# A change to a kernel

A Trainium2 kernel in Tile for eight cores. Each change is traced through the code before it is run; then its result is given, and at the end why.

## The reference

~~~python
import numpy as np
import jax
import jax.numpy as jnp
def _softmax(x, axis=-1):
    return jax.nn.softmax(x, axis=axis)
def _gelu(x):
    return jax.nn.gelu(x, approximate=True)
def _silu(x):
    return jax.nn.silu(x)
def _sigmoid(x):
    return jax.nn.sigmoid(x)
def _layernorm(x, axis=-1, eps=1e-05):
    m = jnp.mean(x, axis=axis, keepdims=True)
    v = jnp.var(x, axis=axis, keepdims=True)
    return (x - m) / jnp.sqrt(v + eps)
def _scatter_add(tgt, idx, src, axis=0):
    return tgt.at[idx].add(src)
def _segment_sum(src, seg, n):
    return jax.ops.segment_sum(src, seg, n)
kernel_name = 'mk_seq_preln_d1_jaxref_r8_9956cf'
def setup_float32(seed: int=0):
    np.random.seed(seed)
    _w = jnp.asarray
    def _L0_attn_setup():
        import jax, jax.numpy as jnp
        import numpy as np
        NUM_HEADS = 16
        EPS = 1e-06
        def _split_heads(t, h):
            b, s, d = t.shape
            return t.reshape(b, s, h, d // h).transpose(0, 2, 1, 3)
        key = jax.random.key(0)
        ks = jax.random.split(key, 6)
        b, s, d = (4, 512, 128)
        scale = 1.0 / np.sqrt(d)
        return {'x': jax.random.normal(ks[0], (b, s, d), dtype=jnp.float32), 'wq': jax.random.normal(ks[1], (d, d), dtype=jnp.float32) * scale, 'wk': jax.random.normal(ks[2], (d, d), dtype=jnp.float32) * scale, 'wv': jax.random.normal(ks[3], (d, d), dtype=jnp.float32) * scale, 'wo': jax.random.normal(ks[4], (d, d), dtype=jnp.float32) * scale, 'bo': jnp.zeros((d,), dtype=jnp.float32)}
    _L0_attn_in = _L0_attn_setup()
    def _L0_ffn_setup():
        import jax, jax.numpy as jnp
        import numpy as np
        D_MODEL = 128
        N_EXPERTS = 16
        TOP_K = 2
        EXPERT_DIM = 128
        SHARED_DIM = 256
        B, T = (2, 128)
        key = jax.random.key(0)
        ks = jax.random.split(key, 7)
        std = 0.02
        return {'x': jax.random.normal(ks[0], (B, T, D_MODEL), dtype=jnp.float32), 'router_w': jax.random.normal(ks[1], (N_EXPERTS, D_MODEL), dtype=jnp.float32) * std, 'gate_up_w': jax.random.normal(ks[2], (N_EXPERTS, D_MODEL, 2 * EXPERT_DIM), dtype=jnp.float32) * std, 'down_w': jax.random.normal(ks[3], (N_EXPERTS, EXPERT_DIM, D_MODEL), dtype=jnp.float32) * std, 'shared_gate_w': jax.random.normal(ks[4], (SHARED_DIM, D_MODEL), dtype=jnp.float32) * std, 'shared_up_w': jax.random.normal(ks[5], (SHARED_DIM, D_MODEL), dtype=jnp.float32) * std, 'shared_down_w': jax.random.normal(ks[6], (D_MODEL, SHARED_DIM), dtype=jnp.float32) * std}
    _L0_ffn_in = _L0_ffn_setup()
    _d = {'L0_attn_x': _L0_attn_in['x'], 'L0_attn_wq': _L0_attn_in['wq'], 'L0_attn_wk': _L0_attn_in['wk'], 'L0_attn_wv': _L0_attn_in['wv'], 'L0_attn_wo': _L0_attn_in['wo'], 'L0_attn_bo': _L0_attn_in['bo'], 'L0_ffn_router_w': _L0_ffn_in['router_w'], 'L0_ffn_gate_up_w': _L0_ffn_in['gate_up_w'], 'L0_ffn_down_w': _L0_ffn_in['down_w'], 'L0_ffn_shared_gate_w': _L0_ffn_in['shared_gate_w'], 'L0_ffn_shared_up_w': _L0_ffn_in['shared_up_w'], 'L0_ffn_shared_down_w': _L0_ffn_in['shared_down_w']}
    _x0 = _d['L0_attn_x']
    _d['L0_attn_x'] = jax.random.normal(jax.random.fold_in(jax.random.key(0), 1), (16, 256, 128), dtype=_x0.dtype)
    del _x0
    return _d
def reference_float32(L0_attn_x, L0_attn_wq, L0_attn_wk, L0_attn_wv, L0_attn_wo, L0_attn_bo, L0_ffn_router_w, L0_ffn_gate_up_w, L0_ffn_down_w, L0_ffn_shared_gate_w, L0_ffn_shared_up_w, L0_ffn_shared_down_w):
    def _L0_attn_ref(x, wq, wk, wv, wo, bo):
        import jax, jax.numpy as jnp
        import numpy as np
        NUM_HEADS = 16
        EPS = 1e-06
        def _split_heads(t, h):
            b, s, d = t.shape
            return t.reshape(b, s, h, d // h).transpose(0, 2, 1, 3)
        h = NUM_HEADS
        q = _split_heads(x @ wq.T, h)
        k = _split_heads(x @ wk.T, h)
        v = _split_heads(x @ wv.T, h)
        qf = jax.nn.elu(q) + 1.0
        kf = jax.nn.elu(k) + 1.0
        k_sum = jnp.sum(kf, axis=-2)
        denom = jnp.sum(qf * k_sum[:, :, None, :], axis=-1, keepdims=True) + EPS
        kv = jnp.einsum('bhsd,bhse->bhde', kf, v)
        q_kv = jnp.einsum('bhsd,bhde->bhse', qf, kv)
        out = q_kv / denom
        b, _, s, dh = out.shape
        out = out.transpose(0, 2, 1, 3).reshape(b, s, h * dh)
        return out @ wo.T + bo
    def _L0_ffn_ref(x, router_w, gate_up_w, down_w, shared_gate_w, shared_up_w, shared_down_w):
        import jax, jax.numpy as jnp
        import numpy as np
        D_MODEL = 128
        N_EXPERTS = 16
        TOP_K = 2
        EXPERT_DIM = 128
        SHARED_DIM = 256
        B, T = (2, 128)
        Bb, Tt, C = x.shape
        N = Bb * Tt
        E = gate_up_w.shape[0]
        logits = jnp.einsum('btc,ec->bte', x, router_w)
        top_vals, top_idx = jax.lax.top_k(logits, TOP_K)
        gates = jax.nn.sigmoid(top_vals)
        xf = x.reshape(N, C)
        sel = top_idx.reshape(N, TOP_K)
        gw = gates.reshape(N, TOP_K)
        w_full = jnp.zeros((N, E), dtype=x.dtype).at[jnp.arange(N)[:, None], sel].add(gw)
        gu = jnp.einsum('nc,ech->neh', xf, gate_up_w)
        gate, up = jnp.split(gu, 2, axis=-1)
        h = jax.nn.silu(gate) * up
        out_all = jnp.einsum('neh,ehc->nec', h, down_w)
        moe = jnp.einsum('ne,nec->nc', w_full, out_all).reshape(Bb, Tt, C)
        sg = jnp.einsum('btc,sc->bts', x, shared_gate_w)
        su = jnp.einsum('btc,sc->bts', x, shared_up_w)
        shared = jnp.einsum('bts,cs->btc', jax.nn.silu(sg) * su, shared_down_w)
        return moe + shared
    x = L0_attn_x
    x = x + _L0_attn_ref(_layernorm(x, axis=-1), L0_attn_wq, L0_attn_wk, L0_attn_wv, L0_attn_wo, L0_attn_bo)
    x = x + _L0_ffn_ref(_layernorm(x, axis=-1), L0_ffn_router_w, L0_ffn_gate_up_w, L0_ffn_down_w, L0_ffn_shared_gate_w, L0_ffn_shared_up_w, L0_ffn_shared_down_w)
    return x
_drawn_inputs = setup_float32
def setup_float32(seed=0):
    import zlib
    import numpy as np
    out = dict(_drawn_inputs(seed))
    spreads = {'L0_attn_bo': (0.0, 0.1)}
    factors = {'L0_attn_wq': 3.425,
     'L0_ffn_router_w': 8.0,
     'L0_ffn_gate_up_w': 8.0,
     'L0_ffn_down_w': 8.0,
     'L0_ffn_shared_gate_w': 6.899,
     'L0_ffn_shared_up_w': 6.837,
     'L0_ffn_shared_down_w': 6.81}
    for name, (base, spread) in spreads.items():
        noise = np.random.default_rng([zlib.crc32(name.encode()), seed]).standard_normal(out[name].shape)
        drawn = base * np.exp(spread * noise) if base else spread * noise
        out[name] = jnp.asarray(drawn.astype(out[name].dtype))
    for name, factor in factors.items():
        out[name] = (out[name] * factor).astype(out[name].dtype)
    return out
def setup_inputs():
    return {k: jnp.asarray(v).astype(jnp.bfloat16) for k, v in setup_float32(0).items()}
def reference(**inputs):
    out = reference_float32(**{k: v.astype(jnp.float32) for k, v in inputs.items()})
    return jax.tree.map(lambda v: v.astype(jnp.bfloat16), out)
~~~

## The kernel

This version passes the check below.

~~~python
from concourse import bass, mybir
from concourse.masks import make_identity
BF = mybir.dt.bfloat16
F32 = mybir.dt.float32
AF = mybir.ActivationFunctionType
OP = mybir.AluOpType
E = 16
EPS_LN = 1e-5
EPS_ATTN = 1e-6
def input_shard_spec():
    return {"L0_attn_x": (("core_a", "core_b", "hbm"), None, None)}
def kernel(tc, ins, outs):
    nc = tc.nc
    x = ins["L0_attn_x"]
    out = outs[0]
    V, S, T, G = nc.vector, nc.scalar, nc.tensor, nc.gpsimd
    with (
        tc.sbuf_pool(name="const", bufs=1) as cp,
        tc.sbuf_pool(name="work", bufs=2) as wp,
        tc.sbuf_pool(name="ffn", bufs=3) as fp,
        tc.psum_pool(name="ps", bufs=6) as pp,
        tc.psum_pool(name="acc", bufs=1) as ap_,
        tc.tile_pool(name="dram", bufs=1, space=bass.MemoryType.DRAM) as dp,
    ):
        S.preload_act_table_set("natural_log_exp_and_others")
        xs = [cp.tile([128, 2, 128], BF, name=f"x{b}") for b in range(2)]
        nc.sync.dma_start(out=xs[0][:], in_=x[0].rearrange("(p j) c -> p j c", p=128))
        wa = cp.tile([128, 4, 128], BF, name="wa")
        S.dma_start(out=wa[:, 0, :], in_=ins["L0_attn_wq"][:, :])
        nc.sync.dma_start(out=wa[:, 1, :], in_=ins["L0_attn_wk"][:, :])
        S.dma_start(out=wa[:, 2, :], in_=ins["L0_attn_wv"][:, :])
        nc.sync.dma_start(out=xs[1][:], in_=x[1].rearrange("(p j) c -> p j c", p=128))
        S.dma_start(out=wa[:, 3, :], in_=ins["L0_attn_wo"][:, :])
        bo2 = cp.tile([1, 2, 128], BF, name="bo2")
        rw = cp.tile([E, 128], BF, name="rw")
        nc.sync.dma_start(out=rw[:], in_=ins["L0_ffn_router_w"][:, :])
        for j in range(2):
            nc.sync.dma_start(out=bo2[:, j, :], in_=ins["L0_attn_bo"][:].rearrange("(o c) -> o c", o=1))
        sg = cp.tile([128, 2, 128], BF, name="sg")
        su = cp.tile([128, 2, 128], BF, name="su")
        sd = cp.tile([128, 256], BF, name="sd")
        nc.sync.dma_start(out=sg[:], in_=ins["L0_ffn_shared_gate_w"].rearrange("(t p) c -> p t c", p=128))
        nc.sync.dma_start(out=su[:], in_=ins["L0_ffn_shared_up_w"].rearrange("(t p) c -> p t c", p=128))
        nc.sync.dma_start(out=sd[:], in_=ins["L0_ffn_shared_down_w"][:, :])
        gu = []
        dn = []
        for q in range(4):
            g_ = cp.tile([128, 4, 256], BF, name=f"gu{q}")
            d_ = cp.tile([128, 4, 128], BF, name=f"dn{q}")
            nc.sync.dma_start(out=g_[:], in_=ins["L0_ffn_gate_up_w"][4 * q : 4 * q + 4].rearrange("e c h -> c e h"))
            nc.sync.dma_start(out=d_[:], in_=ins["L0_ffn_down_w"][4 * q : 4 * q + 4].rearrange("e h c -> h e c"))
            gu.append(g_)
            dn.append(d_)
        idb = cp.tile([128, 128], BF, name="idb")
        idf = cp.tile([128, 128], F32, name="idf")
        make_identity(nc, idf[:])
        V.tensor_copy(idb[:], idf[:])
        mask = cp.tile([128, 2, 16, 8], BF, name="mask")
        V.memset(mask[:], 1.0)
        G.affine_select(out=mask[:], in_=mask[:], pattern=[[0, 2], [-8, 16], [0, 8]], base=0,
                        channel_multiplier=1, compare_op=OP.is_ge, fill=0.0)
        G.affine_select(out=mask[:], in_=mask[:], pattern=[[0, 2], [8, 16], [0, 8]], base=7,
                        channel_multiplier=-1, compare_op=OP.is_ge, fill=0.0)
        ones = cp.tile([1, 256], BF, name="ones")
        V.memset(ones[:], 1.0)
        epsb = cp.tile([128, 1], F32, name="epsb")
        V.memset(epsb[:], EPS_LN)
        epsa = cp.tile([128, 1], F32, name="epsa")
        V.memset(epsa[:], EPS_ATTN)
        neg1 = cp.tile([128, 1], F32, name="neg1")
        V.memset(neg1[:], -1.0)
        vext = []
        for b in range(2):
            v_ = cp.tile([128, 2, 256], BF, name=f"vext{b}")
            V.memset(v_[:, :, 128:256], 1.0)
            vext.append(v_)
        def ps(name):
            return pp.tile([128, 512], F32, name=name, tag="ps")
        def psb(name):
            return pp.tile([128, 1024], BF, name=name, tag="ps")
        wt_ps = psb("wt_ps")
        for i in range(4):
            T.transpose(wt_ps[:, 128 * i : 128 * i + 128], wa[:, i, :], idb[:])
        wt = cp.tile([128, 512], BF, name="wt")
        S.copy(wt[:], wt_ps[:, 0:512])
        sw_ps = psb("sw_ps")
        for i in range(2):
            T.transpose(sw_ps[:, 128 * i : 128 * i + 128], sg[:, i, :], idb[:])
            T.transpose(sw_ps[:, 256 + 128 * i : 384 + 128 * i], su[:, i, :], idb[:])
            T.transpose(sw_ps[:, 512 + 128 * i : 640 + 128 * i], sd[:, 128 * i : 128 * i + 128], idb[:])
        T.transpose(sw_ps[:, 768:784], rw[:], idb[0:E, 0:E])
        sw = cp.tile([128, 768], BF, name="sw")
        V.tensor_copy(sw[:], sw_ps[:, 0:768])
        rwt = cp.tile([128, E], F32, name="rwt")
        V.tensor_copy(rwt[:], sw_ps[:, 768:784])
        acc = [ap_.tile([128, 2, 128], F32, name=f"acc{b}") for b in range(2)]
        wdram = [dp.tile([E, 256], BF, name=f"wdram{b}") for b in range(2)]
        xn2T = [cp.tile([128, 256], BF, name=f"xn2T{b}") for b in range(2)]
        wb = [cp.tile([128, E, 256], BF, name=f"wb{b}") for b in range(2)]
        def layernorm(src, dst, pre):
            st = wp.tile([128, 2, 6], F32, name=pre + "st")
            mv = wp.tile([128, 2, 2], F32, name=pre + "mv")
            for j in range(2):
                V.bn_stats(st[:, j, :], src[:, j, :])
            for j in range(2):
                V.bn_aggr(mv[:, j, :], st[:, j, :])
            r = wp.tile([128, 2], F32, name=pre + "r")
            S.activation(r[:], mv[:, :, 1], AF.Ln, bias=epsb[:])
            S.activation(r[:], r[:], AF.Exp, scale=-0.5)
            for j in range(2):
                V.tensor_scalar(dst[:, j, :], src[:, j, :], mv[:, j, 0:1], r[:, j : j + 1], OP.subtract, OP.mult)
        def attention(b):
            xb = xs[b]
            xn = wp.tile([128, 2, 128], BF, name="xn")
            layernorm(xb, xn, "l1")
            tp = psb("tp")
            for j in range(2):
                T.transpose(tp[:, 128 * j : 128 * j + 128], xn[:, j, :], idb[:])
            xnT = wp.tile([128, 256], BF, name="xnT")
            S.copy(xnT[:], tp[:, 0:256])
            qp = ps("qp")
            T.matmul(qp[:, 0:256], ones[:, 0:128], ones[:], start=True, stop=False)
            T.matmul(qp[:, 0:256], wt[:, 0:128], xnT[:], start=False, stop=True)
            kv = ps("kv")
            for j in range(2):
                T.matmul(kv[:, 256 * j : 256 * j + 256], xnT[:, 128 * j : 128 * j + 128], wt[:, 128:384], start=True, stop=True)
            kv3 = kv[:].rearrange("p (j f) -> p j f", j=2)
            ek = wp.tile([128, 2, 128], BF, name="ek")
            eq = wp.tile([128, 256], BF, name="eq")
            k1 = wp.tile([128, 2, 128], BF, name="k1")
            S.activation(ek[:], kv3[:, :, 0:128], AF.Exp)
            V.tensor_scalar(ek[:], ek[:], 1.0, None, OP.min)
            kf = wp.tile([128, 2, 128], BF, name="kf")
            V.scalar_tensor_tensor(kf[:], kv3[:, :, 0:128], 1.0, ek[:], OP.add, OP.max)
            S.copy(vext[b][:, :, 0:128], kv3[:, :, 128:256])
            S.activation(eq[:], qp[:, 0:256], AF.Exp, bias=neg1[:])
            qf = wp.tile([128, 256], BF, name="qf")
            V.scalar_tensor_tensor(qf[:], eq[:], 1.0, qp[:, 0:256], OP.min, OP.max)
            kvs = ps("kvs")
            for j in range(2):
                T.matmul(kvs[:, 0:256], kf[:, j, :], vext[b][:, j, :], start=(j == 0), stop=(j == 1))
            bd = wp.tile([128, 256], BF, name="bd")
            V.tensor_tensor(bd[:], kvs[:, 0:256], mask[:].rearrange("p a h d -> p (a h d)"), OP.mult)
            den = ps("den")
            T.matmul(den[:, 0:256], bd[:, 128:256], qf[:], start=True, stop=True)
            num = ps("num")
            T.matmul(num[:, 0:256], bd[:, 0:128], qf[:], start=True, stop=True)
            ld = wp.tile([128, 256], F32, name="ld")
            S.activation(ld[:], den[:, 0:256], AF.Ln, bias=epsa[:])
            S.activation(ld[:], ld[:], AF.Exp, scale=-1.0)
            at = wp.tile([128, 256], BF, name="at")
            V.tensor_tensor(at[:], num[:, 0:256], ld[:], OP.mult)
            a = acc[b]
            T.matmul(a[:].rearrange("p j c -> p (j c)"), idb[:], xb[:].rearrange("p j c -> p (j c)"), start=True, stop=False, skip_group_check=True)
            T.matmul(a[:].rearrange("p j c -> p (j c)"), ones[:, 0:128], bo2[:].rearrange("p j c -> p (j c)"), start=False, stop=False, skip_group_check=True)
            for j in range(2):
                T.matmul(a[:, j, :], at[:, 128 * j : 128 * j + 128], wt[:, 384:512], start=False, stop=(j == 1), skip_group_check=True)
            xn2 = wp.tile([128, 2, 128], F32, name="xn2")
            layernorm(a, xn2, "l2")
            tp2 = ps("tp2")
            for j in range(2):
                T.transpose(tp2[:, 128 * j : 128 * j + 128], xn2[:, j, :], idf[:])
            xf = wp.tile([128, 256], F32, name="xf")
            V.tensor_copy(xf[:], tp2[:, 0:256])
            S.copy(xn2T[b][:], tp2[:, 0:256])
            lg = ps("lg")
            for j in range(2):
                T.matmul(lg[:, E * j : E * j + E], xf[:, 128 * j : 128 * j + 128], rwt[:], start=True, stop=True)
            sgm = wp.tile([128, 2 * E], F32, name="sgm")
            S.activation(sgm[:], lg[:, 0 : 2 * E], AF.Exp, scale=-1.0)
            m8 = wp.tile([128, 2, 8], F32, name="m8")
            for j in range(2):
                V.max(m8[:, j, :], lg[:, E * j : E * j + E])
            V.tensor_scalar(sgm[:], sgm[:], 1.0, None, OP.add)
            V.reciprocal(sgm[:], sgm[:])
            w = wp.tile([128, 2, E], BF, name="w")
            for j in range(2):
                V.scalar_tensor_tensor(w[:, j, :], lg[:, E * j : E * j + E], m8[:, j, 1:2], sgm[:, E * j : E * j + E], OP.is_ge, OP.mult)
            wtp = psb("wtp")
            for j in range(2):
                T.transpose(wtp[0:E, 128 * j : 128 * j + 128], w[:, j, :], idb[:])
            wT = wp.tile([E, 256], BF, name="wT")
            V.tensor_copy(wT[:], wtp[0:E, 0:256])
            nc.sync.dma_start(out=wdram[b][:], in_=wT[:])
            src = wdram[b][:].rearrange("(o e) t -> o e t", o=1)
            for h in range(4):
                nc.sync.dma_start(out=wb[b][:, 4 * h : 4 * h + 4, :], in_=src[:, 4 * h : 4 * h + 4, :].to_broadcast([128, 4, 256]))
        def ffn_pair(b, gw, uw, dw, urhs):
            g = ps("g")
            u = ps("u")
            for i in range(2):
                T.matmul(g[:, 256 * i : 256 * i + 256], gw[i], xn2T[b][:], start=True, stop=True)
            for i in range(2):
                T.matmul(u[:, 256 * i : 256 * i + 256], uw[i], urhs[i], start=True, stop=True)
            s = fp.tile([128, 512], BF, name="s")
            S.activation(s[:], g[:], AF.Silu)
            h = fp.tile([128, 512], BF, name="h")
            V.tensor_tensor(h[:], u[:], s[:], OP.mult)
            for i in range(2):
                for j in range(2):
                    T.matmul(acc[b][:, j, :], h[:, 256 * i + 128 * j : 256 * i + 128 * j + 128], dw[i], start=False, stop=True, skip_group_check=True)
        def ffn(b):
            ffn_pair(b, [sw[:, 128 * i : 128 * i + 128] for i in range(2)],
                     [sw[:, 256 + 128 * i : 384 + 128 * i] for i in range(2)],
                     [sw[:, 512 + 128 * i : 640 + 128 * i] for i in range(2)],
                     [xn2T[b][:]] * 2)
            for pr in range(8):
                q, e0 = pr // 2, 2 * (pr % 2)
                xw = fp.tile([128, 2, 256], BF, name="xw", bufs=4)
                eng = V if pr % 2 else G
                eng.tensor_tensor(xw[:], xn2T[b][:].rearrange("p (o t) -> p o t", o=1).to_broadcast([128, 2, 256]),
                                  wb[b][:, 2 * pr : 2 * pr + 2, :], OP.mult)
                ffn_pair(b, [gu[q][:, e0 + i, 0:128] for i in range(2)],
                         [gu[q][:, e0 + i, 128:256] for i in range(2)],
                         [dn[q][:, e0 + i, :] for i in range(2)],
                         [xw[:, i, :] for i in range(2)])
        res = [cp.tile([128, 256], BF, name=f"res{b}") for b in range(2)]
        every = [cp.tile([128, 8, 256], BF, name=f"every{b}") for b in range(2)]
        attention(0)
        attention(1)
        with tc.collective(replica_groups=[list(range(8))], shared_outs=[every[0][:], every[1][:]], sems=2) as cc:
            for b in range(2):
                ffn(b)
                S.copy(res[b][:], acc[b][:].rearrange("p j c -> p (j c)"))
                inc = cc.remote_dma_broadcast_einops(every[b][:], res[b][:], remote_sem=cc.sems[b], repeat="R p f -> S p R f")
                cc.wait_inc(cc.sems[b], inc, acquire=[every[b][:]])
                nc.sync.dma_start(
                    out=out.rearrange("(r b) (p j) c -> b p r (j c)", b=2, j=2)[b],
                    in_=every[b][:],
                )
~~~

## The check

Each version is built for the chip and then run in the instruction-level simulator with its race detector on. The run must end, and the outputs must be finite and agree with the reference within bounds. A version can fail by a data race, a semaphore race, a deadlock, NaN or inf, wrong values, a read of memory that it has not written, or a refusal by the build. The simulator fills memory that was never written with NaN and refuses most reads of bytes that still belong to an earlier tile. Tile gives a tile its slot at its first write; tiles of one tag take their slots in the order in which the code first writes them, while other ready work may be reordered; a deadlock over slots is found when the kernel is built.

## Change 1, to the kernel above

~~~diff
--- before.py
+++ after.py
@@ -1,12 +1,14 @@
 from concourse import bass, mybir
-from concourse.masks import make_identity
 BF = mybir.dt.bfloat16
+FH = mybir.dt.float16
 F32 = mybir.dt.float32
 AF = mybir.ActivationFunctionType
 OP = mybir.AluOpType
+ET = mybir.EngineType
 E = 16
 EPS_LN = 1e-5
 EPS_ATTN = 1e-6
+SC = 1.0 / 256.0
 def input_shard_spec():
     return {"L0_attn_x": (("core_a", "core_b", "hbm"), None, None)}
 def kernel(tc, ins, outs):
@@ -17,210 +19,278 @@
     with (
         tc.sbuf_pool(name="const", bufs=1) as cp,
         tc.sbuf_pool(name="work", bufs=2) as wp,
-        tc.sbuf_pool(name="ffn", bufs=3) as fp,
+        tc.sbuf_pool(name="ffn", bufs=4) as fp,
         tc.psum_pool(name="ps", bufs=6) as pp,
         tc.psum_pool(name="acc", bufs=1) as ap_,
         tc.tile_pool(name="dram", bufs=1, space=bass.MemoryType.DRAM) as dp,
     ):
-        S.preload_act_table_set("natural_log_exp_and_others")
-        xs = [cp.tile([128, 2, 128], BF, name=f"x{b}") for b in range(2)]
-        nc.sync.dma_start(out=xs[0][:], in_=x[0].rearrange("(p j) c -> p j c", p=128))
-        wa = cp.tile([128, 4, 128], BF, name="wa")
-        S.dma_start(out=wa[:, 0, :], in_=ins["L0_attn_wq"][:, :])
-        nc.sync.dma_start(out=wa[:, 1, :], in_=ins["L0_attn_wk"][:, :])
-        S.dma_start(out=wa[:, 2, :], in_=ins["L0_attn_wv"][:, :])
-        nc.sync.dma_start(out=xs[1][:], in_=x[1].rearrange("(p j) c -> p j c", p=128))
-        S.dma_start(out=wa[:, 3, :], in_=ins["L0_attn_wo"][:, :])
-        bo2 = cp.tile([1, 2, 128], BF, name="bo2")
-        rw = cp.tile([E, 128], BF, name="rw")
-        nc.sync.dma_start(out=rw[:], in_=ins["L0_ffn_router_w"][:, :])
-        for j in range(2):
-            nc.sync.dma_start(out=bo2[:, j, :], in_=ins["L0_attn_bo"][:].rearrange("(o c) -> o c", o=1))
-        sg = cp.tile([128, 2, 128], BF, name="sg")
-        su = cp.tile([128, 2, 128], BF, name="su")
-        sd = cp.tile([128, 256], BF, name="sd")
-        nc.sync.dma_start(out=sg[:], in_=ins["L0_ffn_shared_gate_w"].rearrange("(t p) c -> p t c", p=128))
-        nc.sync.dma_start(out=su[:], in_=ins["L0_ffn_shared_up_w"].rearrange("(t p) c -> p t c", p=128))
-        nc.sync.dma_start(out=sd[:], in_=ins["L0_ffn_shared_down_w"][:, :])
-        gu = []
-        dn = []
-        for q in range(4):
-            g_ = cp.tile([128, 4, 256], BF, name=f"gu{q}")
-            d_ = cp.tile([128, 4, 128], BF, name=f"dn{q}")
-            nc.sync.dma_start(out=g_[:], in_=ins["L0_ffn_gate_up_w"][4 * q : 4 * q + 4].rearrange("e c h -> c e h"))
-            nc.sync.dma_start(out=d_[:], in_=ins["L0_ffn_down_w"][4 * q : 4 * q + 4].rearrange("e h c -> h e c"))
-            gu.append(g_)
-            dn.append(d_)
-        idb = cp.tile([128, 128], BF, name="idb")
-        idf = cp.tile([128, 128], F32, name="idf")
-        make_identity(nc, idf[:])
-        V.tensor_copy(idb[:], idf[:])
-        mask = cp.tile([128, 2, 16, 8], BF, name="mask")
-        V.memset(mask[:], 1.0)
-        G.affine_select(out=mask[:], in_=mask[:], pattern=[[0, 2], [-8, 16], [0, 8]], base=0,
-                        channel_multiplier=1, compare_op=OP.is_ge, fill=0.0)
-        G.affine_select(out=mask[:], in_=mask[:], pattern=[[0, 2], [8, 16], [0, 8]], base=7,
-                        channel_multiplier=-1, compare_op=OP.is_ge, fill=0.0)
-        ones = cp.tile([1, 256], BF, name="ones")
-        V.memset(ones[:], 1.0)
-        epsb = cp.tile([128, 1], F32, name="epsb")
-        V.memset(epsb[:], EPS_LN)
-        epsa = cp.tile([128, 1], F32, name="epsa")
-        V.memset(epsa[:], EPS_ATTN)
-        neg1 = cp.tile([128, 1], F32, name="neg1")
-        V.memset(neg1[:], -1.0)
-        vext = []
-        for b in range(2):
-            v_ = cp.tile([128, 2, 256], BF, name=f"vext{b}")
-            V.memset(v_[:, :, 128:256], 1.0)
-            vext.append(v_)
-        def ps(name):
-            return pp.tile([128, 512], F32, name=name, tag="ps")
-        def psb(name):
-            return pp.tile([128, 1024], BF, name=name, tag="ps")
-        wt_ps = psb("wt_ps")
-        for i in range(4):
-            T.transpose(wt_ps[:, 128 * i : 128 * i + 128], wa[:, i, :], idb[:])
-        wt = cp.tile([128, 512], BF, name="wt")
-        S.copy(wt[:], wt_ps[:, 0:512])
-        sw_ps = psb("sw_ps")
-        for i in range(2):
-            T.transpose(sw_ps[:, 128 * i : 128 * i + 128], sg[:, i, :], idb[:])
-            T.transpose(sw_ps[:, 256 + 128 * i : 384 + 128 * i], su[:, i, :], idb[:])
-            T.transpose(sw_ps[:, 512 + 128 * i : 640 + 128 * i], sd[:, 128 * i : 128 * i + 128], idb[:])
-        T.transpose(sw_ps[:, 768:784], rw[:], idb[0:E, 0:E])
-        sw = cp.tile([128, 768], BF, name="sw")
-        V.tensor_copy(sw[:], sw_ps[:, 0:768])
-        rwt = cp.tile([128, E], F32, name="rwt")
-        V.tensor_copy(rwt[:], sw_ps[:, 768:784])
-        acc = [ap_.tile([128, 2, 128], F32, name=f"acc{b}") for b in range(2)]
-        wdram = [dp.tile([E, 256], BF, name=f"wdram{b}") for b in range(2)]
-        xn2T = [cp.tile([128, 256], BF, name=f"xn2T{b}") for b in range(2)]
-        wb = [cp.tile([128, E, 256], BF, name=f"wb{b}") for b in range(2)]
-        def layernorm(src, dst, pre):
-            st = wp.tile([128, 2, 6], F32, name=pre + "st")
-            mv = wp.tile([128, 2, 2], F32, name=pre + "mv")
-            for j in range(2):
-                V.bn_stats(st[:, j, :], src[:, j, :])
-            for j in range(2):
-                V.bn_aggr(mv[:, j, :], st[:, j, :])
-            r = wp.tile([128, 2], F32, name=pre + "r")
-            S.activation(r[:], mv[:, :, 1], AF.Ln, bias=epsb[:])
-            S.activation(r[:], r[:], AF.Exp, scale=-0.5)
-            for j in range(2):
-                V.tensor_scalar(dst[:, j, :], src[:, j, :], mv[:, j, 0:1], r[:, j : j + 1], OP.subtract, OP.mult)
-        def attention(b):
-            xb = xs[b]
-            xn = wp.tile([128, 2, 128], BF, name="xn")
-            layernorm(xb, xn, "l1")
-            tp = psb("tp")
-            for j in range(2):
-                T.transpose(tp[:, 128 * j : 128 * j + 128], xn[:, j, :], idb[:])
-            xnT = wp.tile([128, 256], BF, name="xnT")
-            S.copy(xnT[:], tp[:, 0:256])
-            qp = ps("qp")
-            T.matmul(qp[:, 0:256], ones[:, 0:128], ones[:], start=True, stop=False)
-            T.matmul(qp[:, 0:256], wt[:, 0:128], xnT[:], start=False, stop=True)
-            kv = ps("kv")
-            for j in range(2):
-                T.matmul(kv[:, 256 * j : 256 * j + 256], xnT[:, 128 * j : 128 * j + 128], wt[:, 128:384], start=True, stop=True)
-            kv3 = kv[:].rearrange("p (j f) -> p j f", j=2)
-            ek = wp.tile([128, 2, 128], BF, name="ek")
-            eq = wp.tile([128, 256], BF, name="eq")
-            k1 = wp.tile([128, 2, 128], BF, name="k1")
-            S.activation(ek[:], kv3[:, :, 0:128], AF.Exp)
-            V.tensor_scalar(ek[:], ek[:], 1.0, None, OP.min)
-            kf = wp.tile([128, 2, 128], BF, name="kf")
-            V.scalar_tensor_tensor(kf[:], kv3[:, :, 0:128], 1.0, ek[:], OP.add, OP.max)
-            S.copy(vext[b][:, :, 0:128], kv3[:, :, 128:256])
-            S.activation(eq[:], qp[:, 0:256], AF.Exp, bias=neg1[:])
-            qf = wp.tile([128, 256], BF, name="qf")
-            V.scalar_tensor_tensor(qf[:], eq[:], 1.0, qp[:, 0:256], OP.min, OP.max)
-            kvs = ps("kvs")
-            for j in range(2):
-                T.matmul(kvs[:, 0:256], kf[:, j, :], vext[b][:, j, :], start=(j == 0), stop=(j == 1))
-            bd = wp.tile([128, 256], BF, name="bd")
-            V.tensor_tensor(bd[:], kvs[:, 0:256], mask[:].rearrange("p a h d -> p (a h d)"), OP.mult)
-            den = ps("den")
-            T.matmul(den[:, 0:256], bd[:, 128:256], qf[:], start=True, stop=True)
-            num = ps("num")
-            T.matmul(num[:, 0:256], bd[:, 0:128], qf[:], start=True, stop=True)
-            ld = wp.tile([128, 256], F32, name="ld")
-            S.activation(ld[:], den[:, 0:256], AF.Ln, bias=epsa[:])
-            S.activation(ld[:], ld[:], AF.Exp, scale=-1.0)
-            at = wp.tile([128, 256], BF, name="at")
-            V.tensor_tensor(at[:], num[:, 0:256], ld[:], OP.mult)
-            a = acc[b]
-            T.matmul(a[:].rearrange("p j c -> p (j c)"), idb[:], xb[:].rearrange("p j c -> p (j c)"), start=True, stop=False, skip_group_check=True)
-            T.matmul(a[:].rearrange("p j c -> p (j c)"), ones[:, 0:128], bo2[:].rearrange("p j c -> p (j c)"), start=False, stop=False, skip_group_check=True)
-            for j in range(2):
-                T.matmul(a[:, j, :], at[:, 128 * j : 128 * j + 128], wt[:, 384:512], start=False, stop=(j == 1), skip_group_check=True)
-            xn2 = wp.tile([128, 2, 128], F32, name="xn2")
-            layernorm(a, xn2, "l2")
-            tp2 = ps("tp2")
-            for j in range(2):
-                T.transpose(tp2[:, 128 * j : 128 * j + 128], xn2[:, j, :], idf[:])
-            xf = wp.tile([128, 256], F32, name="xf")
-            V.tensor_copy(xf[:], tp2[:, 0:256])
-            S.copy(xn2T[b][:], tp2[:, 0:256])
-            lg = ps("lg")
-            for j in range(2):
-                T.matmul(lg[:, E * j : E * j + E], xf[:, 128 * j : 128 * j + 128], rwt[:], start=True, stop=True)
-            sgm = wp.tile([128, 2 * E], F32, name="sgm")
-            S.activation(sgm[:], lg[:, 0 : 2 * E], AF.Exp, scale=-1.0)
-            m8 = wp.tile([128, 2, 8], F32, name="m8")
-            for j in range(2):
-                V.max(m8[:, j, :], lg[:, E * j : E * j + E])
-            V.tensor_scalar(sgm[:], sgm[:], 1.0, None, OP.add)
-            V.reciprocal(sgm[:], sgm[:])
-            w = wp.tile([128, 2, E], BF, name="w")
-            for j in range(2):
-                V.scalar_tensor_tensor(w[:, j, :], lg[:, E * j : E * j + E], m8[:, j, 1:2], sgm[:, E * j : E * j + E], OP.is_ge, OP.mult)
-            wtp = psb("wtp")
-            for j in range(2):
-                T.transpose(wtp[0:E, 128 * j : 128 * j + 128], w[:, j, :], idb[:])
-            wT = wp.tile([E, 256], BF, name="wT")
-            V.tensor_copy(wT[:], wtp[0:E, 0:256])
-            nc.sync.dma_start(out=wdram[b][:], in_=wT[:])
-            src = wdram[b][:].rearrange("(o e) t -> o e t", o=1)
-            for h in range(4):
-                nc.sync.dma_start(out=wb[b][:, 4 * h : 4 * h + 4, :], in_=src[:, 4 * h : 4 * h + 4, :].to_broadcast([128, 4, 256]))
-        def ffn_pair(b, gw, uw, dw, urhs):
-            g = ps("g")
-            u = ps("u")
-            for i in range(2):
-                T.matmul(g[:, 256 * i : 256 * i + 256], gw[i], xn2T[b][:], start=True, stop=True)
-            for i in range(2):
-                T.matmul(u[:, 256 * i : 256 * i + 256], uw[i], urhs[i], start=True, stop=True)
-            s = fp.tile([128, 512], BF, name="s")
-            S.activation(s[:], g[:], AF.Silu)
-            h = fp.tile([128, 512], BF, name="h")
-            V.tensor_tensor(h[:], u[:], s[:], OP.mult)
-            for i in range(2):
-                for j in range(2):
-                    T.matmul(acc[b][:, j, :], h[:, 256 * i + 128 * j : 256 * i + 128 * j + 128], dw[i], start=False, stop=True, skip_group_check=True)
-        def ffn(b):
-            ffn_pair(b, [sw[:, 128 * i : 128 * i + 128] for i in range(2)],
-                     [sw[:, 256 + 128 * i : 384 + 128 * i] for i in range(2)],
-                     [sw[:, 512 + 128 * i : 640 + 128 * i] for i in range(2)],
-                     [xn2T[b][:]] * 2)
-            for pr in range(8):
-                q, e0 = pr // 2, 2 * (pr % 2)
-                xw = fp.tile([128, 2, 256], BF, name="xw", bufs=4)
-                eng = V if pr % 2 else G
-                eng.tensor_tensor(xw[:], xn2T[b][:].rearrange("p (o t) -> p o t", o=1).to_broadcast([128, 2, 256]),
-                                  wb[b][:, 2 * pr : 2 * pr + 2, :], OP.mult)
-                ffn_pair(b, [gu[q][:, e0 + i, 0:128] for i in range(2)],
-                         [gu[q][:, e0 + i, 128:256] for i in range(2)],
-                         [dn[q][:, e0 + i, :] for i in range(2)],
-                         [xw[:, i, :] for i in range(2)])
         res = [cp.tile([128, 256], BF, name=f"res{b}") for b in range(2)]
         every = [cp.tile([128, 8, 256], BF, name=f"every{b}") for b in range(2)]
-        attention(0)
-        attention(1)
-        with tc.collective(replica_groups=[list(range(8))], shared_outs=[every[0][:], every[1][:]], sems=2) as cc:
+        with (
+            tc.collective(replica_groups=[list(range(8))], shared_outs=[every[0][:], every[1][:]], sems=2) as cc,
+            tc.manual_schedule(engines={ET.PE, ET.Activation, ET.DVE, ET.Pool, ET.SP}),
+        ):
+            def ps(name):
+                return pp.tile([128, 512], F32, name=name, tag="ps")
+            def psh(name):
+                return pp.tile([128, 1024], FH, name=name, tag="ps")
+            xs = [cp.tile([128, 2, 128], BF, name=f"x{b}") for b in range(2)]
+            wa = cp.tile([128, 4, 128], BF, name="wa")
+            bo1 = cp.tile([1, 128], BF, name="bo1")
+            rw = cp.tile([E, 128], BF, name="rw")
+            sg = cp.tile([128, 2, 128], BF, name="sg")
+            su = cp.tile([128, 2, 128], BF, name="su")
+            sd = cp.tile([128, 256], BF, name="sd")
+            gu = [cp.tile([128, 4, 256], BF, name=f"gu{q}") for q in range(4)]
+            dn = [cp.tile([128, 4, 128], BF, name=f"dn{q}") for q in range(4)]
             for b in range(2):
-                ffn(b)
+                nc.sync.dma_start(out=xs[b][:], in_=x[b].rearrange("(p j) c -> p j c", p=128))
+            S.dma_start(out=wa[:, 1, :], in_=ins["L0_attn_wk"][:, :])
+            S.dma_start(out=wa[:, 2, :], in_=ins["L0_attn_wv"][:, :])
+            S.dma_start(out=wa[:, 0, :], in_=ins["L0_attn_wq"][:, :])
+            S.preload_act_table_set("natural_log_exp_and_others")
+            nc.sync.dma_start(out=wa[:, 3, :], in_=ins["L0_attn_wo"][:, :])
+            nc.sync.dma_start(out=bo1[:], in_=ins["L0_attn_bo"][:].rearrange("(o c) -> o c", o=1))
+            nc.sync.dma_start(out=rw[:], in_=ins["L0_ffn_router_w"][:, :])
+            nc.sync.dma_start(out=sg[:], in_=ins["L0_ffn_shared_gate_w"].rearrange("(t p) c -> p t c", p=128))
+            nc.sync.dma_start(out=su[:], in_=ins["L0_ffn_shared_up_w"].rearrange("(t p) c -> p t c", p=128))
+            nc.sync.dma_start(out=sd[:], in_=ins["L0_ffn_shared_down_w"][:, :])
+            for q in range(4):
+                nc.sync.dma_start(out=gu[q][:], in_=ins["L0_ffn_gate_up_w"][4 * q : 4 * q + 4].rearrange("e c h -> c e h"))
+                nc.sync.dma_start(out=dn[q][:], in_=ins["L0_ffn_down_w"][4 * q : 4 * q + 4].rearrange("e h c -> h e c"))
+            idh = cp.tile([128, 128], FH, name="idh")
+            G.memset(idh[:], 1.0)
+            G.affine_select(out=idh[:], in_=idh[:], pattern=[[-1, 128]], base=0, channel_multiplier=1,
+                            compare_op=OP.is_equal, fill=0.0)
+            zz = cp.tile([128, 512], FH, name="zz")
+            V.memset(zz[:], 0.0)
+            mask = cp.tile([128, 2, 16, 8], FH, name="mask")
+            G.memset(mask[:], SC)
+            G.affine_select(out=mask[:], in_=mask[:], pattern=[[0, 2], [-8, 16], [0, 8]], base=0,
+                            channel_multiplier=1, compare_op=OP.is_ge, fill=0.0)
+            G.affine_select(out=mask[:], in_=mask[:], pattern=[[0, 2], [8, 16], [0, 8]], base=7,
+                            channel_multiplier=-1, compare_op=OP.is_ge, fill=0.0)
+            ones = cp.tile([1, 256], BF, name="ones")
+            V.memset(ones[:], 1.0)
+            kone = cp.tile([1, 2, 128], BF, name="kone")
+            V.memset(kone[:, 0, :], 1.0)
+            V.memset(kone[:, 1, :], 0.0)
+            epsb = cp.tile([128, 1], F32, name="epsb")
+            V.memset(epsb[:], EPS_LN)
+            epsa = cp.tile([128, 1], F32, name="epsa")
+            V.memset(epsa[:], EPS_ATTN * SC)
+            mhalf = cp.tile([128, 2], F32, name="mhalf")
+            V.memset(mhalf[:], -0.5)
+            neg1 = cp.tile([128, 1], F32, name="neg1")
+            V.memset(neg1[:], -1.0)
+            vext = []
+            for b in range(2):
+                v_ = cp.tile([128, 2, 256], FH, name=f"vext{b}")
+                V.memset(v_[:, :, 128:256], 1.0)
+                vext.append(v_)
+            def warm(n, cols=512):
+                d = ps("dummy")
+                for _ in range(n):
+                    T.matmul(d[:, 0:cols], zz[:, 0:128], zz[:, 0:cols], start=True, stop=True)
+            warm(4)
+            acc = [ap_.tile([128, 2, 128], F32, name=f"acc{b}") for b in range(2)]
+            wdram = [dp.tile([E, 256], FH, name=f"wdram{b}") for b in range(2)]
+            xn2T = [cp.tile([128, 256], FH, name=f"xn2T{b}") for b in range(2)]
+            wb = [cp.tile([128, E, 256], FH, name=f"wb{b}") for b in range(2)]
+            def W(shape, dt, name):
+                return [wp.tile(shape, dt, name=name) for _ in range(2)]
+            B2 = range(2)
+            st = W([128, 2, 6], F32, "st")
+            mv = W([128, 2, 2], F32, "mv")
+            r1 = W([128, 2], F32, "r1")
+            xn = W([128, 2, 128], FH, "xn")
+            def stats(src, b, st_, mv_):
+                for j in range(2):
+                    V.bn_stats(st_[b][:, j, :], src[b][:, j, :])
+                for j in range(2):
+                    V.bn_aggr(mv_[b][:, j, :], st_[b][:, j, :])
+            for b in B2:
+                stats(xs, b, st, mv)
+                S.activation(r1[b][:], mv[b][:, :, 1], AF.Ln, bias=epsb[:])
+                S.activation(r1[b][:], r1[b][:], AF.Exp, scale=-0.5)
+            for b in B2:
+                for j in range(2):
+                    V.tensor_scalar(xn[b][:, j, :], xs[b][:, j, :], mv[b][:, j, 0:1], r1[b][:, j : j + 1], OP.subtract, OP.mult)
+            wt = cp.tile([128, 512], BF, name="wt")
+            wt_ps = ps("wt_ps")
+            for i, src in enumerate((1, 2, 0)):
+                T.matmul(wt_ps[:, 128 * i : 128 * i + 128], wa[:, src, :], idh[:], start=True, stop=True)
+            S.copy(wt[:, 0:384], wt_ps[:, 0:384])
+            qp, kv, xnT = [None] * 2, [None] * 2, W([128, 256], FH, "xnT")
+            for b in B2:
+                qp[b] = ps("qp")
+                kv[b] = ps("kv")
+                T.matmul(qp[b][:, 0:256], ones[:, 0:128], ones[:], start=True, stop=False)
+                for j in range(2):
+                    T.matmul(kv[b][:, 256 * j : 256 * j + 256], ones[:, 0:128], kone[:].rearrange("o f c -> o (f c)"), start=(j == 0), stop=False, skip_group_check=True)
+            tp = [None] * 2
+            for b in B2:
+                tp[b] = psh("tp")
+                for j in range(2):
+                    T.transpose(tp[b][:, 128 * j : 128 * j + 128], xn[b][:, j, :], idh[:])
+                S.copy(xnT[b][:], tp[b][:, 0:256])
+                for j in range(2):
+                    T.matmul(kv[b][:, 256 * j : 256 * j + 256], xnT[b][:, 128 * j : 128 * j + 128], wt[:, 0:256], start=False, stop=(j == 1), skip_group_check=True)
+                T.matmul(qp[b][:, 0:256], wt[:, 256:384], xnT[b][:], start=False, stop=True)
+            wo_ps = ps("wo_ps")
+            T.matmul(wo_ps[:, 0:128], wa[:, 3, :], idh[:], start=True, stop=True)
+            kv3 = [kv[b][:].rearrange("p (j f) -> p j f", j=2) for b in B2]
+            ek = W([128, 2, 128], FH, "ek")
+            kf = W([128, 2, 128], FH, "kf")
+            eq = W([128, 256], FH, "eq")
+            qf = W([128, 256], FH, "qf")
+            kvs = [None] * 2
+            for b in B2:
+                S.activation(ek[b][:], kv3[b][:, :, 0:128], AF.Exp, bias=neg1[:])
+                S.activation(eq[b][:], qp[b][:, 0:256], AF.Exp, bias=neg1[:])
+                V.tensor_copy(vext[b][:, :, 0:128], kv3[b][:, :, 128:256])
+                V.scalar_tensor_tensor(kf[b][:], ek[b][:], 1.0, kv3[b][:, :, 0:128], OP.min, OP.max)
+                V.scalar_tensor_tensor(qf[b][:], eq[b][:], 1.0, qp[b][:, 0:256], OP.min, OP.max)
+            S.copy(wt[:, 384:512], wo_ps[:, 0:128])
+            bd = W([128, 256], FH, "bd")
+            for b in B2:
+                kvs[b] = ps("kvs")
+                for j in range(2):
+                    T.matmul(kvs[b][:, 0:256], kf[b][:, j, :], vext[b][:, j, :], start=(j == 0), stop=(j == 1))
+                V.tensor_tensor(bd[b][:], kvs[b][:, 0:256], mask[:].rearrange("p a h d -> p (a h d)"), OP.mult)
+            def prefill(b):
+                a2 = acc[b][:].rearrange("p j c -> p (j c)")
+                T.matmul(a2, idh[:], xs[b][:].rearrange("p j c -> p (j c)"), start=True, stop=False, skip_group_check=True)
+                for j in B2:
+                    T.matmul(acc[b][:, j, :], ones[:, 0:128], bo1[:], start=False, stop=False, skip_group_check=True)
+            den, num = [None] * 2, [None] * 2
+            ld = W([128, 256], F32, "ld")
+            at = W([128, 256], FH, "at")
+            x1T = [None] * 2
+            prefill(0)
+            for b in B2:
+                den[b], num[b] = ps("den"), ps("num")
+                T.matmul(den[b][:, 0:256], bd[b][:, 128:256], qf[b][:], start=True, stop=True)
+                T.matmul(num[b][:, 0:256], bd[b][:, 0:128], qf[b][:], start=True, stop=True)
+                S.activation(ld[b][:], den[b][:, 0:256], AF.Ln, bias=epsa[:])
+                S.activation(ld[b][:], ld[b][:], AF.Exp, scale=-1.0)
+            S.preload_act_table_set("silu_and_others")
+            prefill(1)
+            rst = cp.tile([E, 6], F32, name="rst")
+            rmv = cp.tile([E, 2], F32, name="rmv")
+            rwc = cp.tile([E, 128], F32, name="rwc")
+            idf = cp.tile([E, E], F32, name="idf")
+            for b in B2:
+                V.tensor_tensor(at[b][:], num[b][:, 0:256], ld[b][:], OP.mult)
+            V.bn_stats(rst[:], rw[:])
+            V.bn_aggr(rmv[:], rst[:])
+            V.tensor_scalar(rwc[:], rw[:], rmv[:, 0:1], 0.5, OP.subtract, OP.mult)
+            V.tensor_copy(idf[:], idh[0:E, 0:E])
+            rw_ps = ps("rw_ps")
+            T.transpose(rw_ps[:, 0:E], rwc[:], idf[:])
+            rwt = cp.tile([128, E], F32, name="rwt")
+            V.tensor_copy(rwt[:], rw_ps[:, 0:E])
+            for b in B2:
+                for j in range(2):
+                    T.matmul(acc[b][:, j, :], at[b][:, 128 * j : 128 * j + 128], wt[:, 384:512], start=False, stop=(j == 1), skip_group_check=True)
+                x1T[b] = ps("x1T")
+                T.matmul(x1T[b][:, 0:256], bo1[:], ones[:], start=True, stop=False, skip_group_check=True)
+                for j in range(2):
+                    T.matmul(x1T[b][:, 128 * j : 128 * j + 128], xs[b][:, j, :], idh[:], start=False, stop=False, skip_group_check=True)
+                T.matmul(x1T[b][:, 0:256], wt[:, 384:512], at[b][:], start=False, stop=True, skip_group_check=True)
+            sw_ps = [ps("sw_ps"), ps("sw_ps2")]
+            sw = cp.tile([128, 768], BF, name="sw")
+            for i in range(2):
+                T.matmul(sw_ps[0][:, 128 * i : 128 * i + 128], sg[:, i, :], idh[:], start=True, stop=True)
+                T.matmul(sw_ps[0][:, 256 + 128 * i : 384 + 128 * i], su[:, i, :], idh[:], start=True, stop=True)
+                T.matmul(sw_ps[1][:, 128 * i : 128 + 128 * i], sd[:, 128 * i : 128 * i + 128], idh[:], start=True, stop=True)
+            st2 = W([128, 2, 6], F32, "st2")
+            mv2 = W([128, 2, 2], F32, "mv2")
+            r2 = W([128, 2], F32, "r2")
+            xn2 = W([128, 2, 128], FH, "xn2")
+            xf = W([128, 256], F32, "xf")
+            th = W([128, 2 * E], F32, "th")
+            m8 = W([128, 2, 8], F32, "m8")
+            wg = W([128, 2, E], FH, "wg")
+            wT = W([E, 256], FH, "wT")
+            lg = [None] * 2
+            tp2 = [None] * 2
+            wtp = [None] * 2
+            for b in B2:
+                stats(acc, b, st2, mv2)
+                V.tensor_scalar(r2[b][:], mv2[b][:, :, 1], EPS_LN, None, OP.add)
+                G.tensor_tensor(r2[b][:], r2[b][:], mhalf[:], OP.pow)
+                S.copy(xf[b][:], x1T[b][:, 0:256])
+            S.copy(sw[:, 0:512], sw_ps[0][:])
+            S.copy(sw[:, 512:768], sw_ps[1][:, 0:256])
+            for b in B2:
+                for j in range(2):
+                    V.tensor_scalar(xn2[b][:, j, :], acc[b][:, j, :], mv2[b][:, j, 0:1], r2[b][:, j : j + 1], OP.subtract, OP.mult)
+                lg[b] = ps("lg")
+                for j in range(2):
+                    T.matmul(lg[b][:, E * j : E * j + E], xf[b][:, 128 * j : 128 * j + 128], rwt[:], start=True, stop=True)
+                tp2[b] = psh("tp2")
+                for j in range(2):
+                    T.transpose(tp2[b][:, 128 * j : 128 * j + 128], xn2[b][:, j, :], idh[:])
+                S.copy(xn2T[b][:], tp2[b][:, 0:256])
+                for j in range(2):
+                    S.activation(th[b][:, E * j : E * j + E], lg[b][:, E * j : E * j + E], AF.Tanh, scale=r2[b][:, j : j + 1])
+                for j in range(2):
+                    V.max(m8[b][:, j, :], lg[b][:, E * j : E * j + E])
+                V.tensor_scalar(th[b][:], th[b][:], 0.5, 0.5, OP.mult, OP.add)
+                for j in range(2):
+                    V.scalar_tensor_tensor(wg[b][:, j, :], lg[b][:, E * j : E * j + E], m8[b][:, j, 1:2], th[b][:, E * j : E * j + E], OP.is_ge, OP.mult)
+                wtp[b] = psh("wtp")
+                for j in range(2):
+                    T.transpose(wtp[b][0:E, 128 * j : 128 * j + 128], wg[b][:, j, :], idh[:])
+                V.tensor_copy(wT[b][:], wtp[b][0:E, 0:256])
+                nc.sync.dma_start(out=wdram[b][:], in_=wT[b][:])
+                src = wdram[b][:].rearrange("(o e) t -> o e t", o=1)
+                for h in range(4):
+                    nc.sync.dma_start(out=wb[b][:, 4 * h : 4 * h + 4, :], in_=src[:, 4 * h : 4 * h + 4, :].to_broadcast([128, 4, 256]))
+            seq = [(0, -1), (1, -1)] + [(0, p) for p in range(8)] + [(1, p) for p in range(8)]
+            n = len(seq)
+            xw = [None] * n
+            hh = [None] * n
+            def weights(k):
+                b, p = seq[k]
+                if p < 0:
+                    return ([sw[:, 128 * i : 128 * i + 128] for i in range(2)],
+                            [sw[:, 256 + 128 * i : 384 + 128 * i] for i in range(2)],
+                            [sw[:, 512 + 128 * i : 640 + 128 * i] for i in range(2)])
+                q, e0 = p // 2, 2 * (p % 2)
+                return ([gu[q][:, e0 + i, 0:128] for i in range(2)],
+                        [gu[q][:, e0 + i, 128:256] for i in range(2)],
+                        [dn[q][:, e0 + i, :] for i in range(2)])
+            def make_xw(k):
+                b, p = seq[k]
+                if p < 0:
+                    xw[k] = None
+                    return
+                xw[k] = fp.tile([128, 2, 256], FH, name="xw")
+                eng = V if p % 2 else G
+                eng.tensor_tensor(xw[k][:], xn2T[b][:].rearrange("p (o t) -> p o t", o=1).to_broadcast([128, 2, 256]),
+                                  wb[b][:, 2 * p : 2 * p + 2, :], OP.mult)
+            def front(k):
+                b, p = seq[k]
+                gw, uw, _ = weights(k)
+                g, u = ps("g"), ps("u")
+                for i in range(2):
+                    T.matmul(g[:, 256 * i : 256 * i + 256], gw[i], xn2T[b][:], start=True, stop=True)
+                for i in range(2):
+                    rhs = xw[k][:, i, :] if p >= 0 else xn2T[b][:]
+                    T.matmul(u[:, 256 * i : 256 * i + 256], uw[i], rhs, start=True, stop=True)
+                s = fp.tile([128, 512], BF, name="s")
+                S.activation(s[:], g[:], AF.Silu)
+                hh[k] = fp.tile([128, 512], BF, name="h")
+                V.tensor_tensor(hh[k][:], u[:], s[:], OP.mult)
+            def down(k):
+                b, p = seq[k]
+                _, _, dw = weights(k)
+                for i in range(2):
+                    for j in range(2):
+                        T.matmul(acc[b][:, j, :], hh[k][:, 256 * i + 128 * j : 256 * i + 128 * j + 128], dw[i], start=False, stop=True, skip_group_check=True)
+            def send(b):
                 S.copy(res[b][:], acc[b][:].rearrange("p j c -> p (j c)"))
                 inc = cc.remote_dma_broadcast_einops(every[b][:], res[b][:], remote_sem=cc.sems[b], repeat="R p f -> S p R f")
                 cc.wait_inc(cc.sems[b], inc, acquire=[every[b][:]])
@@ -228,3 +298,16 @@
                     out=out.rearrange("(r b) (p j) c -> b p r (j c)", b=2, j=2)[b],
                     in_=every[b][:],
                 )
+            LA, LD = 2, 2
+            for k in range(LA):
+                make_xw(k)
+            for k in range(n + LD):
+                if k < n:
+                    if k + LA < n:
+                        make_xw(k + LA)
+                    front(k)
+                if k >= LD:
+                    down(k - LD)
+                    if k - LD == 9:
+                        send(0)
+            send(1)
~~~

### Trace

1. Hunks in order.
- Header: `make_identity` goes; `FH`, `ET`, `SC` arrive.
- Pools: `fp` goes from 3 to 4 bufs; `ps` stays at 6 banks and `acc` at 2.
- Body: all moves inside `tc.collective` and `tc.manual_schedule` over five engines, so code order is engine order.
- Constants: fp16 `idh`, `zz`, a `mask` scaled by 1/256, `kone`, `mhalf`; warm matmuls on a `dummy` bank.
- Attention: both batches interleave; many intermediates become fp16; K's +1 is put in by matmul.
- Router: works from `x1T` and centred weights with Tanh.
- FFN: a pipeline over `seq`, 18 entries, LA = LD = 2; `send(0)` after `down(9)`, `send(1)` last.

2. PSUM slots under fixed engine order: can a first write wait on something behind it? The order is dummy, wt_ps, qp0, kv0, qp1, kv1, which fills six. The seventh, tp0, takes dummy's slot after the four warm matmuls, earlier on PE. tp1 takes wt_ps's slot after `S.copy(wt[:, 0:384], ...)`, which depends only on the three weight matmuls. wo_ps needs tp0 released by `S.copy(xnT[0])`; kvs0 needs tp1 released by the second copy; kvs1 and den0 need qp0 and kv0 released by the ek/eq/kf/qf/vext readers. Those readers need only matmuls issued earlier. den, num, rw_ps, x1T and the two sw_ps follow: the num readers are the `at` products, before the router work on V. No cycle here.

3. Router slots: live are x1T0, x1T1, sw_ps and sw_ps2, with rw_ps freed by its V copy. S issues xf0, xf1 and the two sw copies before anything that needs lg. PE issues lg0, tp2 0, wtp0, then batch 1. wtp0 needs `wg[0]`, made on V from lg0 and th0; th0 is on S after the xn2T copy. All sources precede.

4. FFN loop by hand. Before it, xw[0] and xw[1] are None. k=0: make_xw(2) on G (p=0), front(0). k=1: make_xw(3) on V (p=1), front(1). k=2: make_xw(4), front(2), down(0). PSUM holds g,u of three trips, six banks; g3 needs g0 released by Silu 0, which depends on front(0). h4 needs h0 free: down(0) was issued at k=2, before front(4). xw has four slots: make_xw(6) at k=4 needs xw(2), read by front(2) at k=2. Middle trip k=11: make_xw(13), front(11), down(9), send(0); `seq[9]` is (0,7), the last batch-0 entry, so acc0 is complete. Last trips k=18, 19 run down(16), down(17), then send(1). Indices hold.

5. Collective: the broadcast of `res[b]` is issued before each `wait_inc`, on separate semaphores, and every core runs the same order. A wait in code order blocks only work after that core's own send. The scheduler's internals for it are not printed; nothing printed shows a cycle.

6. Accumulation bits. `kv` j=0 has start=True and clears the whole bank's bits; j=1 start=False finds them clear and overwrites, which the Trainium skill states for one bank. The later matmuls add. `prefill` clears acc once; bo1 and attention add; downs add. x1T starts with a 256-column bias matmul and then adds. The fp16 transposes, which clear a bank's bits, go to their own `tp`, `tp2` and `wtp` banks. Sound.

7. Layout of `wt`. `enumerate((1, 2, 0))` gives K at 0:128, V at 128:256, Q at 256:384, Wo at 384:512. kv uses 0:256, q uses 256:384, Wo 384:512. Consistent.

8. Algebra. kv holds k+1, `ek` is exp(k+1-1), kf is max(min(e,1), k+1): right. mask SC scales both num and den, and epsa is scaled by SC: the quotient is kept. Router: rwc is half the centred weight, so lg = logits/(2r); Tanh with scale r2 gives tanh(logits/2), and 0.5t+0.5 is the sigmoid. The top-two order survives a positive factor. pow(var+eps, -0.5) is r.

9. Operand rules. Each `scalar_tensor_tensor` has one PSUM input. `G.tensor_tensor` with pow and the xw products are SBUF only. PSUM writes come only from PE. bf16 stationary with fp16 moving is used in many matmuls; the Trainium skill does not say that mixing 2-byte types is refused. Each new constant is written before its first reader.

10. Ranges of the new fp16 tiles. fp16 ends at 65504, that is exp(11.09).
- xn, xn2: a few units. bd: sums over 256 tokens divided by 256. at, vext, kf: small.
- ek: K weights have standard deviation 1/sqrt(128), so k has about 1; exp(5) is about 150. Fits.
- eq: `S.activation(eq[b][:], qp[b][:, 0:256], AF.Exp, bias=neg1[:])` writes exp(q) before any clamp. `L0_attn_wq` is multiplied by 3.425, so q has standard deviation about 3.4. 11.09 is 3.24 deviations, a one-sided chance near 6e-4. Per core there are 2 x 128 x 256 = 65536 elements, about 39 above the line; over eight cores about 300.

The old tile was bf16, whose exponent range holds exp(17) easily. So the fp16 write holds inf in dozens of places on every core.

11. Does the inf travel? `V.scalar_tensor_tensor(qf[b][:], eq[b][:], 1.0, qp..., OP.min, OP.max)` takes min(inf, 1) = 1 and then max with q+1, so qf is right and outputs stay finite. If a check looks only at outputs, the values pass. The failure list, however, names inf as such, and an inf written to SBUF by an activation is one met on the way. Whether each written value is inspected, or the conversion saturates, is not printed.

12. Remaining fp16: h and s stay bf16; th and ld are fp32; wT is at most 1; xw = w times xn2. None overflows.

13. Weighing. Slots, accumulation bits, layouts and algebra close. The one certain abnormality is inf in `eq`, on all schedules, early in attention; it is harmless to the result through `OP.min` but counts if intermediates are checked. Mixed-dtype matmul refusal is a lesser risk. The forecast is inf on the way, with a sizeable share left for a pass.

Verdict before the run: it produces NaN or inf (chance of passing: 40 in 100).

### Result

The version produced NaN or inf.

~~~text
concourse.bass_interp.WorkerFailure: Worker process crashed during simulation: 1 (exit code 1), 2 (exit code 1), 3 (exit code 1), 4 (exit code 1), 5 (exit code 1), 6 (exit code 1), 7 (exit code 1), 8 (exit code 1)
Worker 1 raised bass_rust.NonfiniteError: eq_257 has 149 nonfinite elements, 0.4547119140625%
(The other workers' errors are in this exception's `raised`, and on stderr.)
~~~

## Trying a fix

Step 10 found this fault. The message names an `eq` tile on worker 1: 149 nonfinite elements are 0.4547% of 32768, one `[128, 256]` tile. The repair can supply exponent range; bf16 suffices, because `OP.min` with 1.0 precedes the fp16 write of `qf`.

~~~diff
--- before.py
+++ after.py
@@ -143,5 +143,5 @@
             ek = W([128, 2, 128], FH, "ek")
             kf = W([128, 2, 128], FH, "kf")
-            eq = W([128, 256], FH, "eq")
+            eq = W([128, 256], BF, "eq")
             qf = W([128, 256], FH, "qf")
             kvs = [None] * 2
~~~

With `eq` in bf16, exp(q) stays finite far beyond the q values here, and the clamp leaves `qf` to hold at most q+1. `ek` comes from unscaled K weights, so its fp16 tile fits. The tile keeps its two-byte size, so space and order do not change. What remains is a later fault in the router, the 18-entry pipeline or the collective that this early stop hid; the trace found none, so a pass is likely. Chance of passing: 85 in 100.

The patched version passed the check.

The run confirms that `eq` in bf16 is enough and that no later fault was hidden; the patched version was not run on a chip. The patch cures the fault for the check and gives up fp16's finer mantissa in `eq`. "`qf` to hold at most q+1" is false for negative q: there `qf` is exp(q), above q+1 and below 1, which fp16 also holds. No other place needs mending.

## Why change 1 failed

The rule comes from the message: the simulator inspects intermediate tiles such as `eq` as well as outputs, and an inf in one of them can end the run, even where a later `OP.min` would remove it. In the passing kernel `eq` was bf16, whose exponent range protected the same unclamped Exp.

On a chip. Only the checker objects to this; by the code and the pages no harm to the result on a chip follows (not run).

The trace in hindsight. The forecast was right, and for the right cause; step 10 decided it.

False in step 10: "about 39 above the line" for a whole core. The message counts 149 in one tile on one worker; the Gaussian estimate for one tile is about 20.

Loose in step 5: "blocks only work after that core's own send". `cc.wait_inc` itself executes nothing and holds no engine here; later accesses to the `acquire` buffer wait, such as the output DMA that reads `every[b]`, which does come after the send.

Step 11 left open whether intermediates are inspected and whether the conversion saturates. The message settles both for the simulator: they are inspected, and its conversion does not saturate. Step 9 left mixed bf16 and fp16 matmuls open; the patched version passes with them.

To carry over. When a change narrows a tile's exponent range from bf16 to fp16, compare the largest value each instruction writes to it with 65504, before any later clamp. An exp stored ahead of its `OP.min` counts at full size.
